# A change to a kernel

A Trainium2 kernel in raw Bass for eight cores. Each change is traced through the code before it is run; then its result is given, and at the end why.

## The inputs

From the reference program:

~~~python
kernel_name = 'mk_seq_preln_d1_jaxref_4096_4e7b45'
~~~

The reference program's inputs, by name, type and shape, before any split over the cores:

~~~text
L0_attn_u: float32 [2, 8192, 4096]
L0_attn_Lambda_ri: float32 [64, 2]
L0_attn_p_ri: float32 [64, 2]
L0_attn_q_ri: float32 [64, 2]
L0_attn_Vc_ri: float32 [64, 64, 2]
L0_attn_Ct_ri: float32 [1, 64, 2]
L0_attn_Bp: float32 [64, 1]
L0_attn_D: float32 [1]
L0_attn_log_step: float32 [1]
L0_ffn_A: float32 [64, 16, 4096]
L0_ffn_B: float32 [64, 4096, 16]
L0_ffn_Wr: float32 [64, 4096]
~~~

## The kernel

This version passes the check below. Parts that the changes do not touch are left out, as marked.

~~~python
import numpy as np
import ml_dtypes
import concourse.bass as bass
import concourse.mybir as mybir
from concourse.bass_utils import run_bass_kernel_spmd
F32 = mybir.dt.float32
BF16 = mybir.dt.bfloat16
AF = mybir.ActivationFunctionType
ALU = mybir.AluOpType
AX = mybir.AxisListType.X
NTOK = 2048
DM = 4096
NG = 8
GT = 256
NC = 16
NCK = NG * NC
NDB = 32
XW = 322
R = 21
# ... lines 20 to 33 stand in the diff
    u_tok = nc.dram_tensor("u_tok", [NTOK, DM], F32, kind="ExternalInput")
    at_in = nc.dram_tensor("at_in", [16, 128, 2048], F32, kind="ExternalInput")
    bt_in = nc.dram_tensor("bt_in", [16, 128, 2048], F32, kind="ExternalInput")
    wrt_in = nc.dram_tensor("wrt_in", [128, NDB * 66], F32, kind="ExternalInput")
    pcol_in = nc.dram_tensor("pcol_in", [128, 21], F32, kind="ExternalInput")
    vcb_in = nc.dram_tensor("vcb_in", [64, 129], F32, kind="ExternalInput")
    cst_in = nc.dram_tensor("cst_in", [128, 341], F32, kind="ExternalInput")
    identf_in = nc.dram_tensor("identf_in", [128, 128], F32, kind="ExternalInput")
    identb_in = nc.dram_tensor("identb_in", [128, 128], BF16, kind="ExternalInput")
    y_out = nc.dram_tensor("y_out", [NCK, 128, 512], F32, kind="ExternalOutput")
    off = [SCRATCH + 128]
    def alloc(name, shape, dtype, at=None):
        a = off[0] if at is None else at
        h = nc.alloc_sbuf_tensor_at(name, shape, dtype, offset=a)
# ... lines 48 to 51 left out
    At_sb = alloc("At_sb", [128, NDB * 1024], BF16)
    BT_OFF = off[0]
    Bt_sb = alloc("Bt_sb", [128, NDB * 1024], BF16)
    X1B = alloc("X1B", [128, NDB * XW], BF16)
    xnr = alloc("xnr", [128, 4 * 512], BF16)
    xm = alloc("xm", [128, 512], F32)
    tokst = alloc("tokst", [128, NST * 512], F32)
    hs = alloc("hs", [128, 512], F32)
    hp = alloc("hp", [128, 2 * 512], BF16)
    HT = alloc("HT", [128, 8 * GT], BF16)
    MbRb = alloc("MbRb", [128, 512], F32)
    state = alloc("state", [128, 2 * GT], BF16)
    cm_T = alloc("cm_T", [128, 256], BF16)
# ... lines 65 to 68 left out
    identb = alloc("identb", [128, 128], BF16)
    onesf = alloc("onesf", [128, 128], F32)
    onesb = alloc("onesb", [128, 128], BF16)
    A1b = alloc("A1b", [128, 1024], BF16)
    W1b = alloc("W1b", [128, 64], F32)
    bns = alloc("bns", [128, 96], F32)
    mv = alloc("mv", [128, 8], F32)
    gcol = alloc("gcol", [128, 32], F32)
# ... lines 77 to 83 left out
    ring = alloc("ring", [128, R * 512], F32)
    assert off[0] <= 229344, off[0]
    po = [BT_OFF]
    def ph0(name, shape, dtype):
        h = nc.alloc_sbuf_tensor_at(name, shape, dtype, offset=po[0])
        sz = int(np.prod(shape[1:])) * (4 if dtype == F32 else 2)
        po[0] += ((sz + 31) // 32) * 32
        return h
    Sch = [ph0(f"Sch{k}", [128, 128], F32) for k in range(16)]
    Tch = [ph0(f"Tch{k}", [128, 128], F32) for k in range(17)]
    XX = ph0("XX", [128, 128], F32)
    U0 = ph0("U0", [128, 257], F32)
    Uf = ph0("Uf", [128, 128], F32)
    Vp = ph0("Vp", [128, 256], F32)
    Dgs = ph0("Dgs", [128, 128], F32)
    Dgt = ph0("Dgt", [128, 128], F32)
    Dg0 = ph0("Dg0", [128, 128], F32)
    Dg1 = ph0("Dg1", [128, 128], F32)
    cst = ph0("cst", [128, 341], F32)
    pcol = ph0("pcol", [128, 21], F32)
    pc = ph0("pc", [128, 21], F32)
    vcb = ph0("vcb", [64, 129], F32)
    wk = ph0("wk", [128, 48], F32)
    LT = ph0("LT", [2, 128], F32)
    RT = ph0("RT", [2, 128], F32)
# ... lines 109 to 119 stand in the diff
    atd = [sem(f"at{k}") for k in range(8)]
    btd = [sem(f"bt{k}") for k in range(8)]
    ldx = [sem(f"ldx{k}") for k in range(NLD)]
    sty = [sem(f"sty{k}") for k in range(NSTO)]
    tkd = [sem(f"tk{k}") for k in range(NST)]
# ... lines 125 to 131 stand in the diff
    v_hs, v_hp, t_tr, s_ht = sem("v_hs"), sem("v_hp"), sem("t_tr"), sem("s_ht")
    t_o, v_y = sem("t_o"), sem("v_y")
    s_wr, t_a1, v_a1 = sem("s_wr"), sem("t_a1"), sem("v_a1")
    IDF = identf.ap()
    JJ, LMASK, SGN = cst.ap()[:, 0:128], cst.ap()[:, 128:320], cst.ap()[:, 320:341]
    S = [t.ap() for t in Sch]
    T = [t.ap() for t in Tch]
    def wc(i, w=1):
        return wk.ap()[:, i:i + w]
    def pcc(i, w=1):
        return pc.ap()[:, i:i + w]
    ISTEP, STEP, BV = wc(0), wc(1), wc(2)
    TS = ["bv", "rt", "sum", "lt", "S0", "T0", "bh"]
    for k in range(1, 18):
        TS += [f"S{k}"] if k <= 15 else []
        TS += [f"T{k}"] if k <= 16 else []
# ... lines 148 to 153 stand in the diff
    AS = ["istep", "step", "ch", "bv", "rt"]
    for k in range(1, 17):
        AS += [f"T{k}"]
        AS += [f"V{k - 1}"] if k <= 8 else []
        AS += [f"U{k - 1}"] if k <= 9 else []
        AS += ["mt"] if k == 8 else []
        AS += ["et"] if k == 10 else []
    AS += ["uf", "o1", "t1", "l64", "l32"]
    AN = {n: i + 1 for i, n in enumerate(AS)}
    VN = {}
    def slot(n):
        return ring.ap()[:, (n % R) * 512:(n % R + 1) * 512]
    def xn(n, b):
        if n < NC:
            return XN0.ap()[:, n * 512 + b * GT:n * 512 + (b + 1) * GT]
        return xnr.ap()[:, (n % 4) * 512 + b * GT:(n % 4) * 512 + (b + 1) * GT]
    def x1b_tile(d, t):
        return X1B.ap()[:, d * XW + 194 * t:d * XW + 194 * t + 128]
    def x1b_chunk(c):
        return bass.AP(X1B, 2 * c * XW, [[NDB * XW, 128], [XW, 2], [194, 2], [1, 128]])
    def bank(k, lo=0, hi=512):
        return B[k].ap()[:, lo:hi]
    def l1n(g, k):
        return 10 * g + k
    def gvn(g, k):
        return 19 * g + k
    def gan(g, k):
# ... lines 181 to 195 stand in the diff
    MEAN = [mv.ap()[:, 4 * t:4 * t + 1] for t in range(2)]
    LNV2, RSTD2 = MV3[:, :, 2:3], MV3[:, :, 3:4]
    RSTD = [mv.ap()[:, 4 * t + 3:4 * t + 4] for t in range(2)]
    def halves(ap):
        return ap.rearrange("p (b j) -> p b j", b=2)
    MEANB = MbRb.ap()[:, 0:GT].unsqueeze(1).broadcast_to([128, 2, GT])
# ... lines 202 to 207 stand in the diff
        return c2[:, t:t + 1]
    def vector_stat(v, q):
# ... lines 210 to 218 stand in the diff
        v.bn_stats(bns.ap()[:, 48 * t + 6 * p:48 * t + 6 * (p + 1)], src).then_inc(v_bn, 1)
    def vector_ln1(v, g):
        v.wait_ge(v_bn, 16 * (g + 1))
        if g:
# ... lines 223 to 228 stand in the diff
            v.wait_ge(v_hp, 4 * (g - 1))
        for t in range(2):
            v.tensor_scalar(hs.ap()[:, 128 * t:128 * (t + 1)], IDF, MEAN[t], None, ALU.mult).then_inc(l1, 1)
        for t in range(2):
            v.tensor_scalar(hs.ap()[:, 256 + 128 * t:256 + 128 * (t + 1)], IDF, RSTD[t], None,
                            ALU.mult).then_inc(l1, 1)
    def vector_setup(v):
        n = [0]
        def done(ins, name=None):
            ins.then_inc(sv, 1)
            n[0] += 1
            if name is not None:
                VN[name] = n[0]
        def own():
            if n[0]:
                v.wait_ge(sv, n[0])
        def tt(out, a, b, op, name=None):
            own()
            done(v.tensor_tensor(out, a, b, op), name)
# ... lines 248 to 256 left out
        def cp(out, a, name=None):
            own()
            done(v.tensor_copy(out, a), name)
# ... lines 260 to 262 left out
        LI2, DEN, RDEN, C4, NC4, S1, S2, HSTEP = [wc(i) for i in range(4, 12)]
        AA, SI2, N2, RR, R4, SGR, SGI = [wc(i) for i in range(12, 19)]
        D0, T2, W, T3, SV = [wc(i, 2) for i in range(20, 30, 2)]
        T4, DP4 = wc(30, 4), wc(34, 4)
        TL, LL = wc(38, 2), wc(40, 2)
        done(v.memset(EPSC, EPS), "memsets")
        done(v.memset(onesb.ap(), 1.0))
        done(v.memset(HT.ap()[:, 0:512], 0.0), "warm")
        done(v.memset(onesf.ap(), 1.0))
        done(v.memset(cm_T.ap(), 0.0), "zero")
        v.wait_ge(ld0, 80)
        tt(pc.ap(), pcol.ap(), SGN, ALU.mult)
        tt(LI2, pcc(1), pcc(1), ALU.mult)
        v.wait_ge(sa, AN["istep"])
        stt(pcc(0), ISTEP, 2.0, pcc(0), ALU.mult, ALU.subtract)
        stt(DEN, pcc(0), pcc(0), LI2, ALU.mult, ALU.add)
        rec(RDEN, DEN)
        ts(D0, pcc(0, 2), RDEN, ALU.mult)
        D0r, D0i = wc(20), wc(21)
        ts(T2, pcc(12, 2), D0i, ALU.mult)
        stt(W, pcc(10, 2), D0r, T2, ALU.mult, ALU.add, "w")
        ts(T3, pcc(16, 2), wc(25), ALU.mult)
        stt(SV, pcc(14, 2), wc(24), T3, ALU.mult, ALU.add, "sv")
        ts(T4, pcc(6, 4), D0i, ALU.mult)
        stt(DP4, pcc(2, 4), D0r, T4, ALU.mult, ALU.add)
        ts(C4, ISTEP, 4.0, ALU.mult)
        ts(NC4, ISTEP, -4.0, ALU.mult)
        ts(S1, D0r, C4, ALU.mult, None, -1.0, ALU.add)
        ts(S2, D0i, C4, ALU.mult)
        vector_stat(v, 0)
        v.wait_ge(st_, TN["sum"])
        ts(AA, bank(3, 0, 1), 1.0, ALU.add)
        cp(SGI, bank(3, 1, 2))
        tt(SI2, SGI, SGI, ALU.mult)
        stt(N2, AA, AA, SI2, ALU.mult, ALU.add)
        rec(RR, N2)
        tt(R4, RR, NC4, ALU.mult)
        tt(SGR, AA, R4, ALU.mult)
        stt(SGI, SGI, -1.0, R4, ALU.mult, ALU.mult)
        ts(TL, DP4[:, 2:4], SGI, ALU.mult)
        stt(LL, DP4[:, 0:2], SGR, TL, ALU.mult, ALU.add, "L")
        ts(Dg0.ap(), IDF, S1, ALU.mult)
        ts(Dg1.ap(), JJ, S2, ALU.mult)
        vector_stat(v, 1)
        v.wait_ge(st_, TN["lt"])
# ... lines 308 to 313 stand in the diff
        tt(T[0], bank(1, 0, 128), Dgt.ap(), ALU.add, "T0")
# ... lines 315 to 320 stand in the diff
            if k <= 15:
# ... lines 322 to 336 stand in the diff
        done(v.reduce_sum(cblk.ap(), lvl.ap().rearrange("p (m c) -> p c m", c=32), axis=AX))
        stt(cblk.ap(), LMASK[:, 0:32], pcc(20), cblk.ap(), ALU.mult, ALU.add)
        own()
# ... lines 340 to 364 stand in the diff
        v.scalar_tensor_tensor(slot(n), bank(4 + n % 4), 2.0, slot(n), ALU.mult, ALU.add).then_inc(v_y, 1)
    def vector_gate(v, g):
        def after(k):
            v.wait_ge(gv, gvn(g, k))
        b3 = B[3].ap()
        gram = [b3[:, 0:128], b3[:, 260:388]]
        raw = [b3[:, 128:192], b3[:, 194:258]]
# ... lines 372 to 380 left out
        for t in range(2):
            v.scalar_tensor_tensor(junk.ap()[:, 128 * t:128 * (t + 1)], gram[t], 1.0 / DM, IDF, ALU.mult, ALU.mult,
                                   accum_out=g1(SSQ, t)).then_inc(gv, 1)
        v.tensor_scalar(g1(NM2, 0), b3[:, 192:193], -1.0 / DM, None, ALU.mult).then_inc(gv, 1)
        v.tensor_scalar(g1(NM2, 1), b3[:, 258:259], -1.0 / DM, None, ALU.mult).then_inc(gv, 1)
        after(4)
        for t in range(2):
            v.scalar_tensor_tensor(tt_[t], W1b.ap()[:, :], g1(NM2, t), raw[t], ALU.mult, ALU.add).then_inc(gv, 1)
        v.tensor_tensor(MSQ, NM2, NM2, ALU.mult).then_inc(gv, 1)
        after(7)
        v.tensor_tensor(NVAR, MSQ, SSQ, ALU.subtract).then_inc(gv, 1)
# ... lines 392 to 409 left out
        for t in range(2):
            i = v.tensor_scalar(GG[t], ww[t], g1(RZ, t), g1(R2, t), ALU.mult, ALU.mult)
            if t:
                i.then_inc(gv, 1)
    def vector_hp(v, g, k):
        t, half, i = k // 2, k % 2, 4 * g + k
        v.wait_ge(t_h, i + 1)
# ... lines 417 to 423 stand in the diff
            v.wait_ge(v_hp, i)
        v.scalar_tensor_tensor(hs.ap()[:, :], A1b.ap()[:, 512 * half:512 * (half + 1)], g1(NM2, t),
                               bank(4 + k), ALU.mult, ALU.add).then_inc(v_hs, 1)
        v.wait_ge(v_hs, i + 1)
        if i >= 2:
            v.wait_ge(t_tr, i - 1)
        gb = G_sb.ap()[:, 64 * t + 32 * half:64 * t + 32 * (half + 1)].unsqueeze(2).broadcast_to([128, 32, 16])
        v.tensor_tensor(hp.ap()[:, 512 * (i % 2):512 * (i % 2 + 1)].rearrange("p (k r) -> p k r", r=16),
                        hs.ap()[:, :].rearrange("p (k r) -> p k r", r=16), gb, ALU.mult).then_inc(v_hp, 1)
    def prog_vector(v):
# ... lines 434 to 447 stand in the diff
            vector_gate(v, g)
            for k in range(4):
                vector_hp(v, g, k)
            if g + 1 < NG:
                for c in range(FILL):
                    vector_x1(v, NC * (g + 1) + c)
            for i in range(NC):
                vector_y(v, NC * g + i)
# ... lines 456 to 468 stand in the diff
            n[0] += 1
            assert TN[name] == n[0], name
            ins.then_inc(st_, 1)
        def mm(out, l, r):
            return t.matmul(out, l, r, start=True, stop=True)
        def warm(k):
            for _ in range(k):
                t.matmul(bank(7), onesb.ap(), HT.ap()[:, 0:512], start=True, stop=True)
        t.wait_ge(sv, VN["warm"])
        warm(8)
        t.wait_ge(ld0, 80)
# ... lines 480 to 495 stand in the diff
            if k <= 16:
                if k >= 2:
                    t.wait_ge(sv, VN[f"S{k - 1}"])
                    t.wait_ge(sa, AN[f"T{k - 1}"])
                if k <= 15:
                    done(mm(bank(0, 0, 128), T[k - 1], S[k - 1]), f"S{k}")
                done(mm(bank(1, 0, 128), S[k - 1], T[k - 1]), f"T{k}")
            if k <= 8:
                w = 1 << (k - 1)
                if k >= 2:
                    t.wait_ge(sa, AN[f"V{k - 2}"])
                else:
                    t.wait_ge(sv, VN["bh"])
                done(mm(bank(2, 0, w), T[k - 1], Vp.ap()[:, 256 - w:256]), f"V{k - 1}")
                t.wait_ge(sa, AN[f"U{k - 2}"] if k >= 2 else AN["ch"])
                done(mm(bank(3, 0, w), S[k - 1], U0.ap()[:, 0:w]), f"U{k - 1}")
            if k == 9:
                t.wait_ge(sa, AN["U7"])
                done(mm(bank(3, 0, 1), S[8], U0.ap()[:, 0:1]), "U8")
            if k == 10:
                t.wait_ge(sa, AN["V7"])
# ... lines 517 to 528 stand in the diff
        t.wait_ge(g_vl, 1)
        for i, m in enumerate((0, 1, 2, 4, 8, 16)):
            w = max(m, 1)
            e = mm(bank(4, 32 * i, 32 * (i + 1)),
# ... lines 533 to 548 stand in the diff
                             start=(d == 0), stop=(d == NDB - 1))
        if q == 7:
            m.then_inc(t_a1, 1)
    def tensor_conv(t, n):
        g, c = n // NC, n % NC
# ... lines 554 to 560 stand in the diff
        if c == 0:
            t.matmul(st, cm_ET.ap()[:, 0:128], xn(n, 0), start=True, stop=False)
            t.matmul(st, cm_ET.ap()[:, 128:256], xn(n, 1), start=False, stop=True).then_inc(t_st, 1)
        t.matmul(out[:, 0:GT], cm_T.ap()[:, 0:128], xn(n, 0), start=True, stop=(c == 0), skip_group_check=True)
        t.matmul(out[:, GT:2 * GT], cm_T.ap()[:, 128:256], xn(n, 0), start=False, stop=False, skip_group_check=True)
        m = t.matmul(out[:, GT:2 * GT], cm_T.ap()[:, 0:128], xn(n, 1), start=False, stop=(c == 0),
                     skip_group_check=True)
        if c:
            t.wait_ge(s_st, stn(g, c))
# ... lines 570 to 573 left out
        if c:
            t.matmul(out[:, 0:GT], cm_O1T.ap()[:, 0:128], cur, start=False, stop=True, skip_group_check=True)
            m = t.matmul(out[:, GT:2 * GT], cm_O1T.ap()[:, 128:256], cur, start=False, stop=True,
                         skip_group_check=True)
        m.then_inc(t_cv, 1)
    def tensor_h(t, g, k, lo, hi):
        ti, half = k // 2, k % 2
        if lo == 0 and g:
            t.wait_ge(v_y, NC * (g - 1) + 12 + k + 1)
        if lo == 0 and g == 0 and k >= 2:
            t.wait_ge(v_a1, 2)
# ... lines 585 to 590 stand in the diff
            m.then_inc(t_h, 1)
    def tensor_scores(t, g, ti):
        if ti == 0:
# ... lines 594 to 600 stand in the diff
                         start=(d == 0), stop=(d == NDB - 1), skip_group_check=True)
        m.then_inc(t_sc, 1)
    def tensor_tr(t, g, k):
        i = 4 * g + k
        t.wait_ge(v_hp, i + 1)
        if i:
            t.wait_ge(s_ht, i)
        pb = B[3].ap().bitcast(BF16)
        for j in range(4):
            m = t.transpose(pb[:, 128 * j:128 * (j + 1)],
                            hp.ap()[:, 512 * (i % 2) + 128 * j:512 * (i % 2) + 128 * (j + 1)], identb.ap()[:, :])
        m.then_inc(t_tr, 1)
    def tensor_out(t, n):
        g, c = n // NC, n % NC
        if c == 0:
            t.wait_ge(s_ht, 4 * (g + 1))
        if n >= 4 and c >= 4:
            t.wait_ge(v_y, n - 3)
        if g == 0 and c % 2 == 0:
# ... lines 620 to 626 stand in the diff
        m.then_inc(t_o, 1)
    def prog_tensor(t):
# ... lines 629 to 643 stand in the diff
                tensor_h(t, g, 0, 8, 16)
                tensor_conv(t, NC * g + 15)
                tensor_h(t, g, 0, 16, NDB)
                tensor_h(t, g, 1, 0, NDB)
                if more:
                    tensor_bcast(t, g + 1)
# ... lines 650 to 653 left out
            tensor_h(t, g, 2, 0, NDB)
# ... lines 655 to 658 left out
            tensor_h(t, g, 3, 24, NDB)
# ... lines 660 to 670 left out
                    for c in conv_after(i):
                        tensor_conv(t, NC * (g + 1) + c)
    def scalar_ln1(a, g):
        a.wait_ge(l1, l1n(g, 2))
        a.activation(LNV2, MV3[:, :, 1:2], AF.Ln, bias=EPSC, scale=1.0).then_inc(l1, 1)
        a.wait_ge(l1, l1n(g, 3))
# ... lines 677 to 687 stand in the diff
            a.wait_ge(t_st, stn(g, c + 1))
            if c >= 1:
                a.wait_ge(t_cv, n)
            a.copy(state.ap()[:, ((c + 1) % 2) * GT:((c + 1) % 2 + 1) * GT], bank(2, 0, GT)).then_inc(s_st, 1)
    def scalar_x1b(a, n):
        a.wait_ge(v_x1, n + 1)
        a.copy(x1b_chunk(n % NC), slot(n).rearrange("p (b t j) -> p b t j", b=2, t=2)).then_inc(s_x1, 1)
    def scalar_store(a, n):
# ... lines 696 to 698 left out
        a.dma_start(out=y_out.ap()[n], in_=slot(n)).then_inc(sty[n % NSTO], 16)
# ... lines 700 to 707 left out
                         bias=g1(NB, t), scale=g1(R2, t)).then_inc(ga, 1)
    def scalar_ht(a, g, k):
        ti, half, i = k // 2, k % 2, 4 * g + k
        a.wait_ge(t_tr, i + 1)
        if g:
            a.wait_ge(t_o, NC * g)
# ... lines 714 to 719 stand in the diff
            n[0] += 1
            assert AN[name] == n[0], name
            ins.then_inc(sa, 1)
        a.wait_ge(sv, VN["memsets"])
        a.activation(gcol.ap()[:, 29:30], EPSC, AF.Exp)
        a.wait_ge(ld0, 80)
        done(a.activation(ISTEP, pcol.ap()[:, 19:20], AF.Exp, scale=-1.0), "istep")
        done(a.activation(STEP, pcol.ap()[:, 19:20], AF.Exp), "step")
        done(a.copy(U0.ap()[:, 0:1], pcol.ap()[:, 18:19]), "ch")
# ... lines 729 to 735 stand in the diff
            if k <= 8:
                w = 1 << (k - 1)
                a.wait_ge(st_, TN[f"V{k - 1}"])
                done(a.copy(Vp.ap()[:, 256 - 2 * w:256 - w], bank(2, 0, w)), f"V{k - 1}")
            if k <= 9:
                w = 1 << (k - 1) if k <= 8 else 1
                a.wait_ge(st_, TN[f"U{k - 1}"])
                o = 1 << (k - 1)
                done(a.copy(U0.ap()[:, o:o + w], bank(3, 0, w)), f"U{k - 1}")
            if k == 8:
                a.wait_ge(sa, AN["T8"])
# ... lines 747 to 771 stand in the diff
            scalar_state(a, c)
            if c:
                scalar_x1b(a, c - 1)
        scalar_x1b(a, NC - 1)
        for g in range(NG):
            n1 = NC * (g + 1)
            more = g + 1 < NG
# ... lines 779 to 804 left out
                for c in cs:
                    scalar_x1b(a, n1 + c)
    def gpsimd_xn(p, n):
        g, c = n // NC, n % NC
        wait_x(p, n)
        if c == 0:
# ... lines 811 to 872 stand in the diff
        if n + R < NCK:
            sync_load(y, n + R)
    def prog_sync(y):
        y.dma_start(out=pcol.ap(), in_=pcol_in.ap()).then_inc(ld0, 16)
        y.dma_start(out=cst.ap(), in_=cst_in.ap()).then_inc(ld0, 16)
        y.dma_start(out=IDF, in_=identf_in.ap()).then_inc(ld0, 16)
        y.dma_start(out=vcb.ap(), in_=vcb_in.ap()).then_inc(ld0, 16)
# ... lines 880 to 904 stand in the diff
        blk.tensor(prog_tensor)
        blk.scalar(prog_scalar)
        blk.gpsimd(prog_gpsimd)
        blk.sync(prog_sync)
    return nc
_NC_CACHE = None
# ... lines 911 to 915 left out
def unlayout(y):
    return y.reshape(NG, NC, 128, 2, GT).transpose(0, 4, 1, 3, 2).reshape(NTOK, DM)
def kernel(L0_attn_u, L0_attn_Lambda_ri, L0_attn_p_ri, L0_attn_q_ri,
# ... lines 919 to 921 left out
    urows = np.ascontiguousarray(np.asarray(L0_attn_u, dtype=np.float32).reshape(16384, DM))
    At = np.asarray(L0_ffn_A, np.float32).transpose(2, 0, 1).reshape(NDB, 128, 1024)
    Bt = np.asarray(L0_ffn_B, np.float32).transpose(0, 2, 1).reshape(8, 128, NDB, 128)
    Wrt = np.zeros((DM, 66), np.float32)
    Wrt[:, 0:64] = np.asarray(L0_ffn_Wr, np.float32).T
# ... lines 927 to 939 left out
    vcb[:, 0:64] = np.asarray(L0_attn_Vc_ri, np.float32)[:, :, 0].T
    vcb[:, 64:128] = np.asarray(L0_attn_Vc_ri, np.float32)[:, :, 1].T
# ... lines 942 to 951 left out
    shared = {
        "at_in": np.ascontiguousarray(At.reshape(16, 2, 128, 1024).transpose(0, 2, 1, 3).reshape(16, 128, 2048)),
        "bt_in": np.ascontiguousarray(
            Bt.transpose(2, 1, 0, 3).reshape(16, 2, 128, 1024).transpose(0, 2, 1, 3).reshape(16, 128, 2048)),
        "wrt_in": np.ascontiguousarray(Wrt.reshape(NDB, 128, 66).transpose(1, 0, 2).reshape(128, NDB * 66)),
# ... lines 957 to 960 left out
    for cidx in range(8):
        rows = urows[cidx * NTOK:(cidx + 1) * NTOK]
        d = dict(shared)
        d["u_tok"] = rows
        d["u_in"] = np.ascontiguousarray(
            rows.reshape(NG, GT, NC, 2, 128).transpose(0, 2, 4, 3, 1).reshape(NCK, 128, 512))
        in_maps.append(d)
    res = run_bass_kernel_spmd(nc, in_maps, core_ids=list(range(8)))
    out = np.empty((16384, DM), np.float32)
    for cidx in range(8):
        out[cidx * NTOK:(cidx + 1) * NTOK] = unlayout(res.results[cidx]["y_out"])
    return out.reshape(2, 8192, DM)
~~~

## The check

Each version is built for the chip and then run in the instruction-level simulator with its race detector on. The run must end, and the outputs must be finite and agree with the reference within bounds. A version can fail by a data race, a semaphore race, a deadlock, NaN or inf, wrong values, a read of memory that it has not written, or a refusal by the build. The simulator fills memory that was never written with NaN and refuses most reads of bytes that still belong to an earlier tile. The race detector takes semaphore waits and drains, with what follows from them, as order. Queue order serves between TensorE's matmuls and transposes, except in the row-tile case below; on another engine it does not order a compute instruction's write after an earlier compute instruction's read, whatever the distance. It also counts as data races, when nothing orders them, two engines on one PSUM bank and 32-partition quadrant, reads included; two matmuls from different row tiles of one tiling mode into one bank and quadrant; and two Pool instructions in which different Q7 cores both read or both write the same 16 partitions, the cores being counted from each operand's start partition. A wait on an engine's compute instruction covers its earlier compute instructions. Most reads of SBUF or PSUM bytes last written under another tensor's name are refused, padding included.

## Change 1, to the kernel above

~~~diff
--- before.py
+++ after.py
@@ -20,14 +20,12 @@
 NST = 3
 NLD = 8
 NSTO = 4
-NP2 = 11
-TLEAD = 2
+NP2 = [8] + [11] * (NG - 1)
 FILL = 3
 LAG = 2
 EPS = 1e-5
 BF = ml_dtypes.bfloat16
 SCRATCH = 2048
-DVE_XN = (6, 7, 8, 9)
 def build_nc():
     nc = bass.Bass("TRN2", target_bir_lowering=False, dynamic_dma_scratch_size=SCRATCH)
     u_in = nc.dram_tensor("u_in", [NCK, 128, 512], F32, kind="ExternalInput")
@@ -109,11 +107,11 @@
     lvl = ph0("lvl", [128, 192], F32)
     VL = ph0("VL", [128, 768], F32)
     cblk = ph0("cblk", [128, 32], F32)
-    xmv = ph0("xmv", [128, 512], F32)
     wrst = ph0("wrst", [128, NDB * 66], F32)
     assert po[0] <= BT_OFF + 49152
     XN0 = nc.alloc_sbuf_tensor_at("XN0", [128, NC * 512], BF16, offset=BT_OFF + 49152)
     TOK0 = nc.alloc_sbuf_tensor_at("TOK0", [128, 2 * DM], F32, offset=SCRATCH + 128 + 32768)
+    TK1 = nc.alloc_sbuf_tensor_at("TK1", [128, 2 * DM], F32, offset=BT_OFF)
     B = [nc.alloc_psum_tensor(f"B{k}", [128, 512], F32) for k in range(8)]
     sem = nc.alloc_semaphore
     ld0, wrd = sem("ld0"), sem("wrd")
@@ -125,7 +123,9 @@
     sv, sa, st_ = sem("setup_v"), sem("setup_a"), sem("setup_t")
     g_vl = sem("g_vl")
     tk0 = [sem(f"tk0_{k}") for k in range(4)]
-    v_xm, v_xn = sem("v_xm"), sem("v_xn")
+    tk1 = [sem(f"tk1_{k}") for k in range(4)]
+    x_tr, x_ev = sem("x_transposed"), sem("x_evicted")
+    n_gp, n_tr, n_ev = sem("xn_normalised"), sem("xn_transposed"), sem("xn_evicted")
     v_bn, l1 = sem("v_bn"), sem("ln1_chain")
     g_xn, t_st, s_st, t_cv, v_x1, s_x1 = sem("g_xn"), sem("t_st"), sem("s_st"), sem("t_cv"), sem("v_x1"), sem("s_x1")
     t_h, t_sc, gv, ga = sem("t_h"), sem("t_sc"), sem("gate_v"), sem("gate_a")
@@ -148,6 +148,7 @@
         TS += [f"V{k - 1}", f"U{k - 1}"] if k <= 8 else []
         TS += ["U8"] if k == 9 else []
         TS += ["et"] if k == 10 else []
+        TS += ["wsum"] if k == 11 else []
         TS += [f"X{k - 13}"] if k >= 13 else []
     TS += ["u", "levels", "t1", "l64", "l32"]
     TN = {n: i + 1 for i, n in enumerate(TS)}
@@ -181,15 +182,28 @@
         return 4 * g + k
     def stn(g, c):
         return 15 * g + c
-    def gxn(n):
-        return n + 1 - sum(1 for k in DVE_XN if k <= n)
     def wait_xn(e, n):
-        if n in DVE_XN:
-            e.wait_ge(v_xn, DVE_XN.index(n) + 1)
+        if n < NC:
+            e.wait_ge(n_ev, 2 * (n // 2) + 2)
         else:
-            e.wait_ge(g_xn, gxn(n))
+            e.wait_ge(g_xn, n - NC + 1)
     def wait_x(e, n):
-        e.wait_ge(ldx[n % NLD], 16 * (n // NLD + 1))
+        if n < NC:
+            e.wait_ge(x_ev, 8 + n // 2 + 1)
+        else:
+            e.wait_ge(ldx[n % NLD], 16 * ((n - NC) // NLD + 1))
+    def x_unit(j):
+        t, p = j // 8, j % 8
+        src = TOK0.ap()[:, 4096 * (p // 4) + 2048 * t + 512 * (p % 4):][:, 0:512]
+        return src, bass.AP(ring, 1024 * p + 128 * t, [[R * 512, 128], [512, 2], [GT, 2], [1, 128]])
+    def xn_unit(j):
+        t, p = j % 2, j // 2
+        src = TOK0.ap()[:, 4096 * (p // 4) + 2048 * t + 512 * (p % 4):][:, 0:512]
+        return (src, xnr.ap()[:, 512 * (j % 4):512 * (j % 4 + 1)],
+                B[3].ap().bitcast(BF16)[:, 512 * (j % 2):512 * (j % 2 + 1)],
+                bass.AP(XN0, 1024 * p + 128 * t, [[NC * 512, 128], [512, 2], [GT, 2], [1, 128]]))
+    def bt_home(q):
+        return (q + 4) % 8
     def conv_after(i):
         return [i - LAG] if i - LAG >= FILL else []
     MV3 = mv.ap().rearrange("p (t k) -> p t k", k=4)
@@ -202,6 +216,7 @@
     RSTDB = MbRb.ap()[:, GT:2 * GT].unsqueeze(1).broadcast_to([128, 2, GT])
     def gc(k, w=2):
         return gcol.ap()[:, 2 * k:2 * k + w]
+    NMR = gcol.ap()[:, 20:22]
     SSQ, NM2, MSQ, NVAR, LNG, R2, NB, Z, RZ = [gc(k) for k in range(9)]
     EPSC = gcol.ap()[:, 30:31]
     def g1(c2, t):
@@ -210,9 +225,12 @@
         t, p = (q % 16) // 8, q % 8
         if q < 16:
             v.wait_ge(tk0[2 * t + p // 4], 16)
-            src = TOK0.ap()[:, DM * t + 512 * p:DM * t + 512 * (p + 1)]
+            src = x_unit(q)[0]
+        elif q < 32:
+            v.wait_ge(tk1[2 * t + p // 4], 16)
+            src = TK1.ap()[:, DM * t + 512 * p:DM * t + 512 * (p + 1)]
         else:
-            v.wait_ge(tkd[q % NST], 16 * ((q - 16) // NST + 1))
+            v.wait_ge(tkd[q % NST], 16 * ((q - 32) // NST + 1))
             src = tokst.ap()[:, (q % NST) * 512:(q % NST + 1) * 512]
         if q >= 16 and q % 16 == 0:
             v.wait_ge(l1, l1n(q // 16 - 1, 2))
@@ -223,6 +241,13 @@
             v.wait_ge(l1, l1n(g, 0))
         for t in range(2):
             v.bn_aggr(mv.ap()[:, 4 * t:4 * t + 2], bns.ap()[:, 48 * t:48 * (t + 1)]).then_inc(l1, 1)
+    def vector_nmr(v):
+        v.wait_ge(l1, l1n(0, 4))
+        v.scalar_tensor_tensor(NMR, MV3[:, :, 0:1].rearrange("p t k -> p (t k)"), -1.0,
+                               MV3[:, :, 3:4].rearrange("p t k -> p (t k)"), ALU.mult, ALU.mult).then_inc(l1, 6)
+    def vector_xn_unit(v, j):
+        v.wait_ge(n_tr, j + 1)
+        v.tensor_copy(xn_unit(j)[3], xn_unit(j)[2].rearrange("p (c b j) -> p c b j", c=2, b=2)).then_inc(n_ev, 1)
     def vector_diag(v, g):
         v.wait_ge(l1, l1n(g, 4))
         if g >= 2:
@@ -308,6 +333,7 @@
         cp(LT.ap(), B[4].ap()[0:2, 0:128], "lt")
         tt(Dgs.ap(), Dg0.ap(), Dg1.ap(), ALU.add)
         tt(Dgt.ap(), Dg0.ap(), Dg1.ap(), ALU.subtract)
+        vector_stat(v, 2)
         v.wait_ge(st_, TN["S0"])
         tt(S[0], bank(0, 0, 128), Dgs.ap(), ALU.add, "S0")
         v.wait_ge(st_, TN["T0"])
@@ -315,6 +341,7 @@
         v.wait_ge(sa, AN["bv"])
         ts(HSTEP, STEP, 0.5, ALU.mult)
         cp(XX.ap(), IDF, "XX")
+        vector_stat(v, 3)
         v.wait_ge(st_, TN["bh"])
         stt(Vp.ap()[:, 255:256], bank(5, 1, 2), BV, HSTEP, ALU.add, ALU.mult, "bh")
         for k in range(1, 18):
@@ -322,15 +349,20 @@
                 v.wait_ge(st_, TN[f"S{k}"])
                 cp(S[k], bank(0, 0, 128), f"S{k}")
             if k <= 8:
-                for q in range(2 + 14 * (k - 1) // 8, 2 + 14 * k // 8):
+                for q in range(4 + 12 * (k - 1) // 8, 4 + 12 * k // 8):
                     vector_stat(v, q)
             if k == 8:
                 vector_ln1(v, 0)
             if k == 10:
-                vector_diag(v, 0)
+                vector_nmr(v)
+            if k == 12:
+                v.wait_ge(st_, TN["wsum"])
+                cp(W1b.ap()[:, :], bank(5, 128, 192), "wsum")
             if k >= 13:
                 v.wait_ge(st_, TN[f"X{k - 13}"])
-                tt(XX.ap(), XX.ap(), bank(6, 0, 128), ALU.add, f"X{k - 13}")
+                tt(XX.ap(), XX.ap(), bank(4, 0, 128), ALU.add, f"X{k - 13}")
+            if k >= 12:
+                vector_xn_unit(v, k - 12)
         v.wait_ge(st_, TN["levels"])
         tt(lvl.ap(), bank(4, 0, 192), LMASK, ALU.mult)
         own()
@@ -340,25 +372,16 @@
         for b in range(4):
             i = v.tensor_copy(cm_T.ap()[32 * b:32 * (b + 1), 32 * b:32 * (b + 1)], cblk.ap()[32 * b:32 * (b + 1), :])
         done(i, "consts")
-        for n_ in DVE_XN:
-            vector_xn(v, n_)
-    def vector_xn(v, n):
-        i = DVE_XN.index(n)
-        wait_x(v, n)
-        v.wait_ge(l1, l1n(0, 10))
-        if i:
-            v.wait_ge(v_xn, i)
-        v.tensor_tensor(halves(xmv.ap()), halves(slot(n)), MEANB, ALU.subtract).then_inc(v_xm, 1)
-        v.wait_ge(v_xm, i + 1)
-        v.tensor_tensor(halves(XN0.ap()[:, n * 512:(n + 1) * 512]), halves(xmv.ap()), RSTDB,
-                        ALU.mult).then_inc(v_xn, 1)
+        vector_xn_unit(v, 6)
+        vector_xn_unit(v, 7)
     def vector_colsums(v):
         v.wait_ge(t_a1, 1)
         v.tensor_copy(A1b.ap()[:, 0:512], bank(6)).then_inc(v_a1, 1)
         v.tensor_copy(A1b.ap()[:, 512:1024], bank(7)).then_inc(v_a1, 1)
-        v.tensor_copy(W1b.ap()[:, :], bank(3, 0, 64)).then_inc(v_a1, 1)
     def vector_x1(v, n):
         v.wait_ge(t_cv, n + 1)
+        if n < NC:
+            wait_x(v, n)
         v.tensor_tensor(slot(n), slot(n), bank(n % 2), ALU.add).then_inc(v_x1, 1)
     def vector_y(v, n):
         v.wait_ge(t_o, n + 1)
@@ -417,7 +440,7 @@
         v.wait_ge(gv, gvn(g, 19))
         if k == 0:
             if g == 0:
-                v.wait_ge(v_a1, 3)
+                v.wait_ge(v_a1, 2)
             if g + 1 < NG:
                 v.wait_ge(l1, l1n(g + 1, 9))
         if i:
@@ -434,14 +457,19 @@
         vector_setup(v)
         for c in range(NC):
             vector_x1(v, c)
+            if c < 8:
+                vector_xn_unit(v, 8 + c)
+            if c == 13:
+                vector_colsums(v)
+            if c >= 12:
+                vector_stat(v, 16 + 2 * (c - 12))
+                vector_stat(v, 17 + 2 * (c - 12))
         for g in range(NG):
             if g:
                 for c in range(NC - LAG, NC):
                     vector_x1(v, NC * g + c)
             if g + 1 < NG:
-                for q in range(NP2 if g else 0, 16):
-                    if g == 0 and q == 12:
-                        vector_colsums(v)
+                for q in range(NP2[g - 1] if g else 8, 16):
                     vector_stat(v, 16 * (g + 1) + q)
                 vector_ln1(v, g + 1)
                 vector_diag(v, g + 1)
@@ -456,13 +484,28 @@
                 if g + 1 < NG:
                     for c in conv_after(i):
                         vector_x1(v, NC * (g + 1) + c)
-                if g + 2 < NG and i >= NC - NP2:
-                    vector_stat(v, 16 * (g + 2) + i - (NC - NP2))
+                if g + 2 < NG and i >= NC - NP2[g]:
+                    vector_stat(v, 16 * (g + 2) + i - (NC - NP2[g]))
     def tensor_bcast(t, g):
         t.wait_ge(l1, l1n(g, 8))
-        if g:
-            t.wait_ge(s_st, stn(g, 0))
-        t.matmul(bank(2 if g else 7), onesf.ap()[:, :], hs.ap()[:, :], start=True, stop=True).then_inc(l1, 1)
+        t.wait_ge(s_st, stn(g, 0))
+        t.matmul(bank(2), onesf.ap()[:, :], hs.ap()[:, :], start=True, stop=True).then_inc(l1, 1)
+    def tensor_x_unit(t, j):
+        src = x_unit(j)[0]
+        t.wait_ge(tk0[2 * (j // 8) + (j % 8) // 4], 16)
+        if j >= 2:
+            t.wait_ge(x_ev, j - 1)
+        for b in range(4):
+            m = t.transpose(bank(6 + j % 2, 128 * b, 128 * (b + 1)), src[:, 128 * b:128 * (b + 1)], IDF)
+        m.then_inc(x_tr, 1)
+    def tensor_xn_unit(t, j):
+        _, src, out, _ = xn_unit(j)
+        t.wait_ge(n_gp, j + 1)
+        if j >= 2:
+            t.wait_ge(n_ev, j - 1)
+        for b in range(4):
+            m = t.transpose(out[:, 128 * b:128 * (b + 1)], src[:, 128 * b:128 * (b + 1)], identb.ap()[:, :])
+        m.then_inc(n_tr, 1)
     def tensor_setup(t):
         n = [0]
         def done(ins, name):
@@ -480,16 +523,19 @@
         done(mm(bank(5, 0, 1), vcb.ap()[:, 0:128], vcb.ap()[:, 128:129]), "bv")
         warm(5)
         t.wait_ge(sv, VN["w"])
-        done(t.transpose(B[6].ap()[0:2, 0:128], wc(24, 2), IDF), "rt")
+        done(t.transpose(B[4].ap()[0:2, 256:384], wc(24, 2), IDF), "rt")
         t.wait_ge(sv, VN["sv"])
         done(mm(bank(3, 0, 2), onesf.ap()[0:64, :], wk.ap()[0:64, 28:30]), "sum")
-        warm(12)
+        for j in range(6):
+            tensor_x_unit(t, j)
         t.wait_ge(sv, VN["L"])
         done(t.transpose(B[4].ap()[0:2, 0:128], wc(40, 2), IDF), "lt")
+        tensor_x_unit(t, 6)
         t.wait_ge(sa, AN["rt"])
         t.wait_ge(sv, VN["lt"])
         done(mm(bank(0, 0, 128), LT.ap(), RT.ap()), "S0")
         done(mm(bank(1, 0, 128), RT.ap(), LT.ap()), "T0")
+        tensor_x_unit(t, 7)
         t.wait_ge(sv, VN["T0"])
         done(mm(bank(5, 1, 2), T[0], BV), "bh")
         for k in range(1, 18):
@@ -517,12 +563,20 @@
                 t.transpose(bank(2, 0, 128), Vp.ap()[:, 0:128], IDF)
                 done(t.transpose(bank(2, 128, 256), Vp.ap()[:, 128:256], IDF), "et")
             if k == 11:
-                tensor_bcast(t, 0)
+                t.wait_ge(s_wr, 1)
+                for d in range(NDB):
+                    m = t.matmul(bank(5, 128, 192), onesb.ap()[:, :], X1B.ap()[:, d * XW + 128:d * XW + 192],
+                                 start=(d == 0), stop=(d == NDB - 1))
+                done(m, "wsum")
             if k >= 13:
                 t.wait_ge(sv, VN[f"X{k - 14}"] if k >= 14 else VN["XX"])
                 if k == 17:
                     t.wait_ge(sa, AN["T16"])
-                done(mm(bank(6, 0, 128), T[k - 1], XX.ap()), f"X{k - 13}")
+                done(mm(bank(4, 0, 128), T[k - 1], XX.ap()), f"X{k - 13}")
+            if 9 <= k <= 16:
+                tensor_x_unit(t, k - 1)
+            if k >= 12:
+                tensor_xn_unit(t, k - 12)
         t.wait_ge(sv, VN["X4"])
         done(mm(bank(5, 0, 257), XX.ap(), U0.ap()), "u")
         t.wait_ge(sa, AN["uf"])
@@ -533,16 +587,20 @@
                    VL.ap()[:, 128 * i:128 * (i + 1)],
                    bass.AP(Uf, 0, [[128, 128], [0, 32 // w], [1, w]]))
         done(e, "levels")
-        done(mm(bank(6, 0, 128), Vp.ap()[:, 127:255], Uf.ap()), "t1")
-        done(mm(B[7].ap()[0:64, 64:128], Vp.ap()[:, 191:255], Uf.ap()[:, 0:64]), "l64")
+        done(mm(bank(2, 256, 384), Vp.ap()[:, 127:255], Uf.ap()), "t1")
+        done(mm(B[1].ap()[0:64, 64:128], Vp.ap()[:, 191:255], Uf.ap()[:, 0:64]), "l64")
         mm(B[2].ap()[0:32, 32:64], Vp.ap()[:, 223:255], Uf.ap()[:, 0:32])
         done(mm(B[2].ap()[64:96, 96:128], Vp.ap()[:, 223:255], Uf.ap()[:, 0:32]), "l32")
+        tensor_xn_unit(t, 6)
+        tensor_xn_unit(t, 7)
+        t.wait_ge(x_ev, 16)
+        tensor_colsums(t, 0)
+        tensor_colsums(t, 1)
         t.wait_ge(sa, AN["l32"])
         t.wait_ge(sv, VN["consts"])
     def tensor_colsums(t, q):
+        t.wait_ge(atd[q], 16)
         for d in range(4 * q, 4 * q + 4):
-            t.matmul(bank(3, 0, 64), onesb.ap()[:, :], X1B.ap()[:, d * XW + 128:d * XW + 192],
-                     start=(d == 0), stop=(d == NDB - 1))
             for h in range(2):
                 m = t.matmul(bank(6 + h), onesb.ap()[:, :],
                              At_sb.ap()[:, d * 1024 + 512 * h:d * 1024 + 512 * (h + 1)],
@@ -554,7 +612,7 @@
         out, st = B[n % 2].ap(), bank(2, 0, GT)
         cur = state.ap()[:, (c % 2) * GT:(c % 2 + 1) * GT]
         wait_xn(t, n)
-        if c == 0:
+        if c == 0 and g:
             t.wait_ge(l1, l1n(g, 10))
         if n >= 2:
             t.wait_ge(v_x1, n - 1)
@@ -585,6 +643,8 @@
         for d in range(lo, hi):
             if k == 0 and d % 2 == 0:
                 t.wait_ge(s_x1, NC * g + d // 2 + 1)
+            if k == 0 and g == 0 and d % 4 == 0:
+                t.wait_ge(atd[d // 4], 16)
             m = t.matmul(bank(4 + k), x1b_tile(d, ti), At_sb.ap()[:, d * 1024 + 512 * half:d * 1024 + 512 * (half + 1)],
                          start=(d == 0), stop=(d == NDB - 1))
         if hi == NDB:
@@ -594,7 +654,7 @@
             if g:
                 t.wait_ge(s_ht, 4 * g)
             else:
-                t.wait_ge(v_a1, 3)
+                t.wait_ge(n_ev, 16)
         for d in range(NDB):
             m = t.matmul(bank(3, 194 * ti, 194 * (ti + 1)), x1b_tile(d, ti),
                          X1B.ap()[:, d * XW + 128 * ti:d * XW + 128 * ti + 194],
@@ -620,7 +680,7 @@
             t.wait_ge(btd[c // 2], 16)
         for b in range(2):
             for kr in range(8):
-                w = (2 * c + b) * 8 + kr
+                w = 32 * bt_home(c // 2) + (c % 2) * 16 + b * 8 + kr
                 m = t.matmul(bank(4 + n % 4, GT * b, GT * (b + 1)), Bt_sb.ap()[:, 128 * w:128 * (w + 1)],
                              HT.ap()[:, GT * kr:GT * (kr + 1)], start=(kr == 0), stop=(kr == 7),
                              skip_group_check=True)
@@ -629,15 +689,18 @@
         tensor_setup(t)
         for c in range(NC):
             tensor_conv(t, c)
+            if c < 8:
+                tensor_xn_unit(t, 8 + c)
+            if c >= 2:
+                tensor_h(t, 0, 0, 2 * c - 4, 2 * c - 2)
+                tensor_h(t, 0, 1, 2 * c - 4, 2 * c - 2)
+            if c >= 2 and c % 2 == 0 and c < 14:
+                tensor_colsums(t, c // 2 + 1)
         for g in range(NG):
             more = g + 1 < NG
             if g == 0:
-                t.wait_ge(s_wr, 1)
-                for q in range(8):
-                    t.wait_ge(atd[q], 16)
-                    tensor_h(t, g, 0, 4 * q, 4 * q + 4)
-                    tensor_h(t, g, 1, 4 * q, 4 * q + 4)
-                    tensor_colsums(t, q)
+                tensor_h(t, 0, 0, 28, 32)
+                tensor_h(t, 0, 1, 28, 32)
             else:
                 tensor_h(t, g, 0, 0, 8)
                 tensor_conv(t, NC * g + 14)
@@ -677,11 +740,9 @@
         a.activation(RSTD2, LNV2, AF.Exp, scale=-0.5).then_inc(l1, 1)
     def scalar_mbrb(a, g):
         a.wait_ge(l1, l1n(g, 9))
-        if g:
-            a.wait_ge(g_xn, gxn(NC * g - 1))
-            if g == 1:
-                a.wait_ge(v_xn, len(DVE_XN))
-        a.copy(MbRb.ap()[:, :], bank(2 if g else 7)).then_inc(l1, 1)
+        if g >= 2:
+            a.wait_ge(g_xn, NC * (g - 1))
+        a.copy(MbRb.ap()[:, :], bank(2)).then_inc(l1, 1)
     def scalar_state(a, n):
         g, c = n // NC, n % NC
         if c < NC - 1:
@@ -714,6 +775,9 @@
         ht3 = HT.ap().rearrange("p (k t j) -> p k t j", t=2, j=128)
         pb = B[3].ap().bitcast(BF16)[:, 0:512].rearrange("p (k j) -> p k j", j=128)
         a.copy(ht3[:, 4 * half:4 * (half + 1), ti, :], pb).then_inc(s_ht, 1)
+    def scalar_x_unit(a, j):
+        a.wait_ge(x_tr, j + 1)
+        a.copy(x_unit(j)[1], bank(6 + j % 2).rearrange("p (c b j) -> p c b j", c=2, b=2)).then_inc(x_ev, 1)
     def scalar_setup(a):
         n = [0]
         def done(ins, name):
@@ -729,7 +793,9 @@
         a.wait_ge(st_, TN["bv"])
         done(a.copy(BV, bank(5, 0, 1)), "bv")
         a.wait_ge(st_, TN["rt"])
-        done(a.copy(RT.ap(), B[6].ap()[0:2, 0:128]), "rt")
+        done(a.copy(RT.ap(), B[4].ap()[0:2, 256:384]), "rt")
+        for j in range(8):
+            scalar_x_unit(a, j)
         for k in range(1, 17):
             a.wait_ge(st_, TN[f"T{k}"])
             done(a.copy(T[k], bank(1, 0, 128)), f"T{k}")
@@ -747,25 +813,25 @@
                 done(a.copy(cm_MtT.ap(), T[8]), "mt")
             if k == 9:
                 scalar_ln1(a, 0)
+                a.wait_ge(wrd, 16)
+                a.copy(X1B.ap().rearrange("p (d k) -> p d k", k=XW)[:, :, 128:194],
+                       wrst.ap().rearrange("p (d k) -> p d k", k=66)).then_inc(s_wr, 1)
             if k == 10:
                 a.wait_ge(st_, TN["et"])
                 done(a.copy(cm_ET.ap(), bank(2, 0, 256)), "et")
-            if k == 11:
-                scalar_mbrb(a, 0)
+            if k >= 9:
+                scalar_x_unit(a, k - 1)
         a.wait_ge(st_, TN["u"])
         done(a.copy(Uf.ap(), bank(5, 0, 128)), "uf")
         done(a.copy(cm_O1T.ap(), bank(5, 1, 257)), "o1")
         a.wait_ge(st_, TN["t1"])
         a.wait_ge(sv, VN["zero"])
-        done(a.copy(cm_T.ap()[:, 128:256], bank(6, 0, 128)), "t1")
+        done(a.copy(cm_T.ap()[:, 128:256], bank(2, 256, 384)), "t1")
         a.wait_ge(st_, TN["l64"])
-        done(a.copy(cm_T.ap()[0:64, 64:128], B[7].ap()[0:64, 64:128]), "l64")
+        done(a.copy(cm_T.ap()[0:64, 64:128], B[1].ap()[0:64, 64:128]), "l64")
         a.wait_ge(st_, TN["l32"])
         a.copy(cm_T.ap()[0:32, 32:64], B[2].ap()[0:32, 32:64])
         done(a.copy(cm_T.ap()[64:96, 96:128], B[2].ap()[64:96, 96:128]), "l32")
-        a.wait_ge(wrd, 16)
-        a.copy(X1B.ap().rearrange("p (d k) -> p d k", k=XW)[:, :, 128:194],
-               wrst.ap().rearrange("p (d k) -> p d k", k=66)).then_inc(s_wr, 1)
     def prog_scalar(a):
         scalar_setup(a)
         for c in range(NC):
@@ -811,62 +877,80 @@
             p.wait_ge(l1, l1n(g, 10))
         if n >= NC + 4:
             p.wait_ge(t_cv, n - 3)
-        i = gxn(n) - 1
+        else:
+            p.wait_ge(n_tr, 16)
+        i = n - NC
         if i:
             p.wait_ge(g_xn, i)
-        out = XN0.ap()[:, n * 512:(n + 1) * 512] if n < NC else xnr.ap()[:, (n % 4) * 512:(n % 4 + 1) * 512]
+        out = xnr.ap()[:, (n % 4) * 512:(n % 4 + 1) * 512]
         p.tensor_tensor(halves(xm.ap()), halves(slot(n)), MEANB, ALU.subtract).then_inc(g_xm, 1)
         p.wait_ge(g_xm, i + 1)
         p.tensor_tensor(halves(out), halves(xm.ap()), RSTDB, ALU.mult).then_inc(g_xn, 1)
     g_xm = sem("g_xm")
-    def gpsimd_weights(p, dst, src, sems, q):
-        p.dma_start(out=dst.ap()[:, 4096 * q:4096 * (q + 1)].rearrange("p (d j) -> p d j", d=2),
+    def gpsimd_weights(p, dst, src, sems, q, home):
+        p.dma_start(out=dst.ap()[:, 4096 * home:4096 * (home + 1)].rearrange("p (d j) -> p d j", d=2),
                     in_=bass.AP(src, 2 * q * 262144, [[2048, 128], [262144, 2], [1, 2048]])).then_inc(sems[q], 16)
+    def gpsimd_xn_unit(p, j):
+        src, out, _, _ = xn_unit(j)
+        if j >= 4:
+            p.wait_ge(n_tr, j - 3)
+        p.tensor_scalar(out, src, RSTD[j % 2], NMR[:, j % 2:j % 2 + 1], ALU.mult, ALU.add).then_inc(n_gp, 1)
     def prog_gpsimd(p):
-        wait_x(p, 8)
+        p.wait_ge(tk0[3], 16)
         for q in range(4):
-            gpsimd_weights(p, At_sb, at_in, atd, q)
+            gpsimd_weights(p, At_sb, at_in, atd, q, q)
         p.wait_ge(sa, AN["V7"])
         for i, m in enumerate((0, 1, 2, 4, 8, 16)):
             w = max(m, 1)
             e = p.tensor_copy(VL.ap()[:, 128 * i:128 * (i + 1)].rearrange("p (a b) -> p a b", b=w),
                               bass.AP(Vp, 255 - m, [[256, 128], [0, 128 // w], [1, w]]))
         e.then_inc(g_vl, 1)
+        p.wait_ge(l1, l1n(0, 10))
+        for j in range(8):
+            gpsimd_xn_unit(p, j)
         p.wait_ge(v_bn, 16)
-        gpsimd_weights(p, At_sb, at_in, atd, 4)
-        gpsimd_weights(p, At_sb, at_in, atd, 5)
-        gpsimd_xn(p, 0)
-        gpsimd_xn(p, 1)
+        p.wait_ge(x_tr, 12)
+        p.wait_ge(n_gp, 8)
+        gpsimd_weights(p, At_sb, at_in, atd, 4, 4)
+        gpsimd_weights(p, At_sb, at_in, atd, 5, 5)
+        for j in range(8, 16):
+            gpsimd_xn_unit(p, j)
+        p.wait_ge(x_tr, 16)
+        p.wait_ge(n_gp, 16)
         p.wait_ge(atd[0], 16)
-        gpsimd_weights(p, At_sb, at_in, atd, 6)
-        gpsimd_xn(p, 2)
-        gpsimd_xn(p, 3)
+        gpsimd_weights(p, At_sb, at_in, atd, 6, 6)
         p.wait_ge(atd[1], 16)
-        gpsimd_weights(p, At_sb, at_in, atd, 7)
-        for c in range(4, NC):
-            if c not in DVE_XN:
-                gpsimd_xn(p, c)
+        gpsimd_weights(p, At_sb, at_in, atd, 7, 7)
         p.wait_ge(sv, VN["consts"])
         p.wait_ge(sa, AN["l32"])
-        p.wait_ge(s_wr, 1)
+        p.wait_ge(tk1[2], 16)
+        for q in range(2):
+            gpsimd_weights(p, Bt_sb, bt_in, btd, q, bt_home(q))
+        p.wait_ge(t_cv, NC)
+        for q in range(2, 4):
+            gpsimd_weights(p, Bt_sb, bt_in, btd, q, bt_home(q))
         p.wait_ge(v_bn, 32)
-        for q in range(6):
-            gpsimd_weights(p, Bt_sb, bt_in, btd, q)
-        p.wait_ge(t_cv, NC)
-        for q in range(6, 8):
-            gpsimd_weights(p, Bt_sb, bt_in, btd, q)
-        for n in range(NC, NCK):
+        for q in range(4, 6):
+            gpsimd_weights(p, Bt_sb, bt_in, btd, q, bt_home(q))
+        gpsimd_xn(p, NC)
+        gpsimd_xn(p, NC + 1)
+        p.wait_ge(btd[0], 16)
+        gpsimd_weights(p, Bt_sb, bt_in, btd, 6, bt_home(6))
+        gpsimd_xn(p, NC + 2)
+        p.wait_ge(btd[1], 16)
+        gpsimd_weights(p, Bt_sb, bt_in, btd, 7, bt_home(7))
+        for n in range(NC + 3, NCK):
             gpsimd_xn(p, n)
     def sync_tok(y, q):
         g, t, k = q // 16, (q % 16) // 8, q % 8
-        if q >= 16 + NST:
+        if q >= 32 + NST:
             y.wait_ge(v_bn, q - NST + 1)
         y.dma_start(out=tokst.ap()[:, (q % NST) * 512:(q % NST + 1) * 512],
                     in_=u_tok.ap()[GT * g + 128 * t:GT * g + 128 * (t + 1), 512 * k:512 * (k + 1)]
                     ).then_inc(tkd[q % NST], 16)
     def sync_load(y, n):
-        if n >= NLD:
-            y.wait_ge(ldx[n % NLD], 16 * (n // NLD))
+        if n >= NC + NLD:
+            y.wait_ge(ldx[n % NLD], 16 * ((n - NC) // NLD))
         y.dma_start(out=slot(n), in_=u_in.ap()[n]).then_inc(ldx[n % NLD], 16)
     def sync_refill(y, n):
         y.wait_ge(sty[n % NSTO], 16 * (n // NSTO + 1))
@@ -880,25 +964,26 @@
         y.dma_start(out=identb.ap(), in_=identb_in.ap()).then_inc(ld0, 16)
         for t in range(2):
             for h in range(2):
-                y.dma_start(out=TOK0.ap()[:, DM * t + 2048 * h:DM * t + 2048 * (h + 1)],
+                y.dma_start(out=TOK0.ap()[:, 4096 * h + 2048 * t:4096 * h + 2048 * (t + 1)],
                             in_=u_tok.ap()[128 * t:128 * (t + 1), 2048 * h:2048 * (h + 1)]).then_inc(tk0[2 * t + h], 16)
-        for n in range(NC):
-            sync_load(y, n)
         y.dma_start(out=wrst.ap(), in_=wrt_in.ap()).then_inc(wrd, 16)
+        y.wait_ge(sv, VN["consts"])
+        y.wait_ge(sa, AN["l32"])
         y.wait_ge(atd[6], 16)
-        for q in range(16, 16 + NST):
-            sync_tok(y, q)
+        for t in range(2):
+            for h in range(2):
+                y.dma_start(out=TK1.ap()[:, DM * t + 2048 * h:DM * t + 2048 * (h + 1)],
+                            in_=u_tok.ap()[GT + 128 * t:GT + 128 * (t + 1), 2048 * h:2048 * (h + 1)]
+                            ).then_inc(tk1[2 * t + h], 16)
         for n in range(NC, R):
             sync_load(y, n)
-        for q in range(16 + NST, 32):
-            sync_tok(y, q)
         for g in range(NG):
             for i in range(NC):
-                if g + 2 < NG and i >= TLEAD:
-                    sync_tok(y, 16 * (g + 2) + i - TLEAD)
+                if g + 2 < NG and i >= 13 - NP2[g]:
+                    sync_tok(y, 16 * (g + 2) + i - 13 + NP2[g])
                 sync_refill(y, NC * g + i)
             if g + 2 < NG:
-                for q in range(NC - TLEAD, 16):
+                for q in range(3 + NP2[g], 16):
                     sync_tok(y, 16 * (g + 2) + q)
     with nc.Block() as blk:
         blk.vector(prog_vector)
~~~

### Trace

1. Hunks in order.
- Constants: `NP2` becomes a list; `TLEAD`, `DVE_XN` go.
- `xmv` goes; `TK1` at `BT_OFF`, 32768 bytes.
- New semaphores `tk1`, `x_tr`, `x_ev`, `n_gp`, `n_tr`, `n_ev`; `TS` gains `wsum`.
- `wait_xn`, `wait_x` recounted; `x_unit` (TOK0, ring), `xn_unit` (TOK0, xnr, bank 3 as bf16, XN0), `bt_home`; `NMR`.
- `vector_stat` gets three sources; `vector_nmr` adds 6 to `l1`; `vector_xn_unit` reads bank 3.
- `vector_setup`: stats respread, `wsum` from bank 5, X from bank 4; `vector_xn` goes; `v_a1` ends at 2.
- `prog_vector` reordered.
- TensorE: `tensor_x_unit` (banks 6/7), `tensor_xn_unit` (bank 3), `rt` and X to bank 4, `wsum` to bank 5, `t1` to bank 2, `l64` to bank 1, early colsums and `tensor_h`, new `w`.
- ScalarE: `scalar_x_unit`, moved reads, `s_wr` copy at k == 9.
- GpSimd: `gpsimd_xn_unit`, weight homes, new waits.
- Sync: TOK0 layout, TK1 loads, shifted `ldx` and `tkd` counts.

2. TOK0. The load (t, h) fills columns 4096h + 2048t and raises `tk0[2t+h]`. Unit j = 13 has t = 1, p = 5, reads column 4096 + 2048 + 512 and waits `tk0[3]`, which matches. At quarters are 8192 bytes, so quarters 4, 5 cover h = 0. Their DMAs wait `v_bn` 16, `x_tr` 12 (j = 8..11 are t = 1, p = 0..3) and `n_gp` 8 (p = 0..3). Quarters 6, 7 wait `x_tr` 16 and `n_gp` 16. Every reader is done before the overwrite.

3. Banks 6/7. Unit j writes `bank(6 + j % 2)` after `x_ev >= j - 1`, the eviction of unit j − 2 from that same bank. Units j and j + 1 sit in different banks. Colsums follow `t.wait_ge(x_ev, 16)`.

4. Bank 4. ScalarE reads `rt` at columns 256:384 and TensorE then writes `lt` at 0:128 of the same bank. Is that ordered? Unit 2 waits `x_ev >= 1`, raised by a ScalarE copy that follows the `rt` copy, and that wait covers it. X0 follows `VN["lt"]`; each later X waits `VN[f"X{k - 14}"]`; `levels` follows `VN["X4"]`.

5. Bank 5. `wsum` at k == 11 waits `s_wr`, so X1B columns 128:192 are written. The earlier readers `bv` and `bh` are covered by `AN["rt"]` and `VN["bh"]`. The `u` matmul waits `VN["X4"]`, later on VectorE than the `wsum` copy. `TS` has `wsum` after S11, T11, as issued.

6. `l1` for group 0: two `bn_aggr`, two activations, then +6 gives 10, equal to `l1n(0, 10)` and `l1n(1, 0)`. The Trainium skill (Trainium Kernel Development and Optimization) gives 1 as the increment for compute semaphores; whether the builder refuses 6 is not decided by the printed lines. GpSimd reads `RSTD` and `NMR` after `l1 >= 10`. Group 1 rewrites `mv` only after VectorE has waited `n_tr >= 16`, which follows `n_gp >= 16`.

7. Bank 3. The target is `B[3].ap().bitcast(BF16)[:, 512 * (j % 2):512 * (j % 2 + 1)]`. The bank is 2048 bytes, 1024 bf16, so both halves lie in one bank on all 128 partitions. Unit j waits `n_gp >= j + 1` and, for j >= 2, `n_ev >= j - 1`: the eviction of unit j − 2, not of j − 1.
- k = 12, TensorE: unit 0 writes bytes 0:1024, `n_tr` = 1.
- k = 12, VectorE: `S12` copy, `wsum` copy, then `vector_xn_unit(v, 0)` reads bank 3 after `n_tr >= 1` alone.
- k = 13, TensorE waits `VN["S12"]`, `AN["T12"]`, `VN["XX"]`, `tk0[3]`, `x_ev >= 11`, `n_gp >= 2`, then unit 1 writes bytes 1024:2048.
Does one of these cover the eviction of unit 0? `S12` and `XX` precede it on VectorE. ScalarE waited on VectorE last through `l1` at k == 9. GpSimd unit 1 follows only `l1 >= 10`, from k == 10. In the other direction the read does not wait `n_tr >= 2`. The write and the read are unordered. The Trainium skill (PSUM — Partial Sum Buffer) states that two engines on one bank and quadrant collide even at disjoint columns, and the check counts this as a data race. The pattern recurs: at the last trip unit 15 waits `n_ev >= 14` while unit 14 may be read.

8. Bank 2. `t1` now lands in `bank(2, 256, 384)`, and ScalarE reads it after `TN["t1"]`. TensorE goes on with `l64` and then the two `l32` matmuls into `B[2]` partitions 0:32 and 64:96 with no wait on `AN["t1"]`. The ScalarE read spans all four quadrants. This is a second unordered bank pair, after k = 17. Bank 1 for `l64` is free, since k == 17 waited `AN["T16"]`.

9. Progress in setup. ScalarE evicts units 0..7 before T1; TensorE issues units 6, 7 before `bh` and needs `AN["T1"]` only at k = 2. `n_gp` needs `l1` 10: VectorE k = 8 (stats 0..3, then 4..15), ScalarE k = 9, VectorE k = 10, all before TensorE k = 12. GpSimd unit j >= 4 waits `n_tr >= j - 3`, which frees xnr slot j % 4. No cycle.

10. Group 0 loop. Chunk n needs units 2(n//2) and the next, hence `n_ev >= 2 * (n // 2) + 2`; n = 8 needs 10, issued at c = 1. Colsums run q = 0, 1, then 2..7 at c = 2..12, so `t_a1` exists for c == 13. `tensor_h` covers d = 0..27 for c = 2..15, then 28..31, each behind `s_x1` and `atd`.

11. TK1 and Bt. TK1 loads wait `consts` and `l32`. Homes 4, 5 (bytes 32768..49151, setup scratch) wait the same; homes 6, 7 (XN0) wait `t_cv` 16; homes 0..3 (TK1) wait `v_bn` 32. For c = 3, `w` = 32·5 + 16 + 8b + kr, quarter 1 at home 5, consistent with the DMA.

12. Counts. `ldx`: n = 16 waits 16, n = 24 waits 32. `tkd`: q = 32, 33, 34 wait 16 on slots 2, 0, 1; q = 35 waits 32. `sync_tok` at g = 0 issues offsets 0..10, then 11..15; later groups 0..13, then 14, 15. q = 35 at i = 8 waits `v_bn` 33, raised by stat 32 at VectorE's i = 8. `g_xn` starts at n = 16, and `scalar_mbrb` waits 16(g − 1). These agree.

13. Weighing. No deadlock, unwritten read or wrong index came out of steps 2 to 12. Two races hold on every schedule: bank 3 (step 7, k = 12/13) and bank 2 (step 8, later). The increment of 6 is an open but unproven build risk. The run is expected to stop on the bank 3 conflict between the transposes of unit 1 and `vector_xn_unit(v, 0)`.

Verdict before the run: it fails with a data race (chance of passing: 4 in 100).

### Result

The version failed with a data race.

~~~text
PsumBankConflict: PSUM bank conflict (core 0): PE WRITE(B3) and the earlier DVE READ(B3) both use PSUM bank 3, partitions 0-31, and nothing orders them: the earlier instruction is DVE instruction #74 and engine PE is only synchronized with DVE instructions through #72.
Prior Instruction I-295 : DVE TensorCopy out=[dt.bfloat16@XN0_127_set:[[8192, 128], [256, 4], [1, 128]]] in=[dt.bfloat16@B3_set:[[1024, 128], [1, 512]]]  update:S[xn_evicted]++1
Current Instruction I-1918 :  PE Matmult out=[dt.bfloat16@B3_set+512:[[1024, 128], [1, 128]]] in=[dt.bfloat16@identb_59_set:[[128, 128], [1, 128]], dt.bfloat16@xnr_46_set+512:[[2048, 128], [1, 128]]] start_tensor_calc=True stop_tensor_calc=True is_transpose=True tile_size=(128, 128) tile_position=(0, 0) 
~~~

## Trying a fix

Step 7 found this: DVE #74, I-295, is the copy of unit 0; PE I-1918 is unit 1's transpose at B3+512, with DVE covered only through #72. The bank needs `n_ev >= j`. Step 8's bank 2 pair is the same slip and needs `AN["t1"]`.

~~~diff
--- before.py
+++ after.py
@@ -502,6 +502,6 @@
         _, src, out, _ = xn_unit(j)
         t.wait_ge(n_gp, j + 1)
-        if j >= 2:
-            t.wait_ge(n_ev, j - 1)
+        if j >= 1:
+            t.wait_ge(n_ev, j)
         for b in range(4):
             m = t.transpose(out[:, 128 * b:128 * (b + 1)], src[:, 128 * b:128 * (b + 1)], identb.ap()[:, :])
@@ -590,4 +590,5 @@
         done(mm(bank(2, 256, 384), Vp.ap()[:, 127:255], Uf.ap()), "t1")
         done(mm(B[1].ap()[0:64, 64:128], Vp.ap()[:, 191:255], Uf.ap()[:, 0:64]), "l64")
+        t.wait_ge(sa, AN["t1"])
         mm(B[2].ap()[0:32, 32:64], Vp.ap()[:, 223:255], Uf.ap()[:, 0:32])
         done(mm(B[2].ap()[64:96, 96:128], Vp.ap()[:, 223:255], Uf.ap()[:, 0:32]), "l32")
~~~

Each bank 3 write now follows the eviction of the unit before it, and the l32 matmuls follow ScalarE's t1 copy. VectorE evicts unit j - 1 without needing unit j: unit 6 after `consts`, unit 8 after chunk 0. The t1 copy needs only earlier TensorE work. No cycle appears. The remaining risk is a later conflict or count in group 0 or 1 that the first stop hid. Chance of passing: 79 in 100.

The patched version passed the check.

The pass confirms that the two waits suffice in the simulator; the patched version was not run on a chip. The patch cures the fault and gives up the overlap of one unit's transposes with the eviction before it, so the second half in `xn_unit` is no longer needed. The bank 2 wait was not tested alone. The forecast's "needs only earlier TensorE work" is too narrow: the `t1` copy also waits `VN["zero"]`, set early on VectorE.

## Why change 1 failed

The rule is the check's, and the Trainium skill (PSUM — Partial Sum Buffer) agrees: two engines on one bank and quadrant collide even at disjoint columns. On a chip an overlap would raise `PSUM_COLLISION` and likely corrupt the values copied to `XN0` (not run).

Before the change GpSimd and VectorE wrote group 0's `XN0` from SBUF; of that normalisation only the broadcast mean and reciprocal deviation passed through PSUM, in bank 7. `t1` had bank 6, away from the `l32` matmuls. The older `tensor_tr` guards bank 3 with `t.wait_ge(s_ht, i)`, the eviction just before.

The trace in hindsight. The forecast before the first run was right, and step 7 decided it. The doubt of step 6 is settled: the build accepted `then_inc(l1, 6)`, since the simulator ran. The bank 2 race of step 8 was never reported, because the first run stopped earlier and the patched version already waits `AN["t1"]`; it follows from the code. Step 2 took the start of `At_sb` from `off` and an `alloc` body that is partly left out.

To carry over. When a change double-buffers a PSUM target between TensorE and an evicting engine, check that the two buffers lie in different banks or quadrants. If they are column halves of one bank, each write and the eviction of the unit just before it must be ordered: the writer waits for that eviction, not for the one two back, or that eviction waits for the write.
